# A change to a kernel

A Trainium2 kernel in raw Bass. Each change is traced through the code before it is run; then its result is given, and at the end why.

## The inputs

From the reference program:

~~~python
kernel_name = 'mk_gnn_resnorm_d2_gnn_r32_086d25'
~~~

The reference program's inputs, by name, type and shape:

~~~text
x: float32 [3125, 256]
src: int32 [53125]
dst: int32 [53125]
edge_attr_32: float32 [53125, 32]
edge_type_3: int32 [53125]
L0_gnn_w1q: float32 [256, 256]
L0_gnn_b1q: float32 [256]
L0_gnn_w1k: float32 [256, 256]
L0_gnn_b1k: float32 [256]
L0_gnn_w1v: float32 [256, 256]
L0_gnn_b1v: float32 [256]
L0_gnn_w1s: float32 [256, 256]
L0_gnn_b1s: float32 [256]
L0_gnn_g1: float32 [256]
L0_gnn_be1: float32 [256]
L0_gnn_w2q: float32 [256, 256]
L0_gnn_b2q: float32 [256]
L0_gnn_w2k: float32 [256, 256]
L0_gnn_b2k: float32 [256]
L0_gnn_w2v: float32 [256, 256]
L0_gnn_b2v: float32 [256]
L0_gnn_w2s: float32 [256, 256]
L0_gnn_b2s: float32 [256]
L0_gnn_g2: float32 [256]
L0_gnn_be2: float32 [256]
L1_gnn_W: float32 [3, 3, 256, 256]
L1_gnn_root: float32 [3, 256, 256]
L1_gnn_bias: float32 [3, 256]
L1_gnn_nn_w: float32 [256, 32]
L1_gnn_nn_b: float32 [256]
~~~

## The kernel

This version passes the check below. Parts that the changes do not touch are left out, as marked.

~~~python
from contextlib import ExitStack
import concourse.bass as bass
from concourse import mybir
ALU = mybir.AluOpType
ACT = mybir.ActivationFunctionType
AX = mybir.AxisListType
F32 = mybir.dt.float32
BF16 = mybir.dt.bfloat16
I32 = mybir.dt.int32
P = 128
N, D = 3125, 256
E = 53125
# ... lines 13 to 20 left out
NWP = NT * WPT
NP = NT * P
NTAIL = N - (NT - 1) * P
T = (E + NW * (P - 1)) // P
U = 8
TU = 2 * U
Q = 4
QUADS = TU // Q
RL = 4
TRIPS = T // TU
PAIRS = T // 2
CT = -(-E // P)
JOBS = NWP + E // P
RPAIRS = -(-JOBS // 2)
PERIOD = 4 * U
PERIODS = RPAIRS // PERIOD
RQUADS = -(-RPAIRS // 2)
QTRIPS = U // 2
RG = P // 2
KE = RG
EB = 4
# ... lines 42 to 49 stand in the diff
FREEMASK, LANDMASK = 511, 255
STARTS = ((4, -1), (15, 0), (25, 1))
AFTER = 4
KEYED, LASTKEY = 32, float(1 << 23)
PITCH = 512
PACK = 4096
EP, EJ = 128, 416
EW = E // EP
ELAST = E - EP * EW
CG = 4
G = EJ // CG
GU = 4
GTRIPS = G // GU
REC = 36
C_SRC, C_NODE, C_KEY = ND, ND + 1, ND + 2
SEG = NREL * W
KVW = D + HEADS * VW
UC, CB = 32, 4
NUC = CT // UC
NGRP = CT // TU
# ... lines 70 to 86 left out
assert NGRP % 2 == 0 and UC == 2 * TU and NT % HG == 0 and NT % DG == 0 and (NT - 1) % OG == 0 and RPAIRS <= FREEMASK and GPAIRS <= LANDMASK
# ... lines 88 to 91 left out
    def inc(self, instruction, by=1):
# ... lines 93 to 95 left out
def live(trip, u, lag, pairs=PAIRS):
    return not isinstance(trip, int) or 0 <= trip * U + u - lag < pairs
def run_steps(eng, lag, step, trips=TRIPS, written=1):
    for trip in range(written):
        for u in range(U):
            step(trip, u)
    with eng.Fori(written, trips) as trip:
        for u in range(U):
# ... lines 104 to 106 left out
def run_periods(eng, step, end, written=1):
# ... lines 108 to 110 left out
    if written < PERIODS:
        with eng.Fori(written, PERIODS) as per:
# ... lines 113 to 116 left out
def pair_of(per, v, lag):
    i = v - lag
    return per * PERIOD + i, i % U, per * (PERIOD // U) + i // U
def alive(per, v, lag):
    return not isinstance(per, int) or 0 <= per * PERIOD + v - lag < RPAIRS
def block_at(per, v, offset):
    m, at = divmod(v - offset, PERIOD)
# ... lines 124 to 133 left out
def tile_of(trip, u, lag):
    return trip * U + (u - lag), (u - lag) % U, trip if u >= lag else trip - 1
# ... lines 136 to 151 left out
def wait_freed(eng, sem, value):
    if not isinstance(value, int) or value > 0:
        eng.wait_ge(sem, value)
assert all(pairs_of_blocks(k) <= min(start_of(k) - AFTER, RPAIRS) for k in range(NT)) and E * KEYED < LASTKEY
def build(nc, a, out):
    ctx = ExitStack()
    with ctx:
# ... lines 159 to 167 left out
        TAB = HALVES * HREC + GPAIRS
        tab_d = dram("job_tables", (1, TAB + 2 * JOBC), I32)
# ... lines 170 to 173 left out
        before = sb("before", [EP, EP], BF16)
        ones_b = sb("ones_b", [P, P], BF16)
        ones_ff = sb("ones_ff", [P, P], F32)
        part_c = sb("part_c", [P, 2], I32)
# ... lines 178 to 182 left out
        part_i = sb("part_i", [P, 1], I32)
        part_m = sb("part_m", [P, 1], I32)
        part_dl = sb("part_dl", [P, 1], F32)
        src_i = sb("src_i", [P, T + TU], I32)
        seg_j = sb("seg_j", [P, RQUADS * Q], F32)
        win_i = sb("win_i", [1, JOBC], I32)
# ... lines 189 to 191 left out
        start_i = sb("start_i", [P, T // P], I32)
# ... lines 193 to 196 left out
        job_t = attn_only[0:1, 0:HALVES * HREC].bitcast(I32)
        free_t = attn_only[0:1, HALVES * HREC:TAB].bitcast(I32)
# ... lines 199 to 211 left out
        at = 0
        st = region[:, 0:2 * NP].rearrange("p (c n) -> p c n", c=2)
        qblk = region[:, 2 * NP:2 * NP + NWP * P].rearrange("p (w c m) -> p w c m", c=2, m=2 * W)
        at = 2 * NP + NWP * P
# ... lines 216 to 231 left out
        gring = sb("gring", [P, TU // 2, KVW], F32)
# ... lines 233 to 238 left out
        src_c = xr_flat[:, 0:CT].bitcast(I32)
# ... lines 240 to 245 left out
        gidx_flat = sb("gidx", [P, 2 * TU], I32)
# ... lines 247 to 253 left out
        dst_e, typ_e, src_e, int_e = (sort_space(EJ, I32) for _ in range(4))
        row_e = sort_space(EJ, I32)
# ... lines 256 to 266 left out
        low_i, high_i = sort_space(EJ, I32), sort_space(EJ, I32)
# ... lines 268 to 277 left out
        tiles_i = sb("tiles_i", [P, NWP], I32)
# ... lines 279 to 290 left out
        sizes, keyed, ranked, shifts, order_f = (sb(n, [P, NT], F32) for n in ("sizes", "keyed", "ranked", "shifts", "order_f"))
        order_t = sb("order_t", [1, NT], I32)
        first_c = sb("first_c", [P, 1], F32)
        zero_c = sb("zero_c", [P, 1], F32)
        pos_f = sb("pos_f", [EP, CG], F32)
        pos_i = sb("pos_i", [EP, CG], I32)
        pos_lo = sb("pos_lo", [EP, CG], I32)
        pos_hi = sb("pos_hi", [EP, CG], I32)
        gring_flat = gring[:, :, :].rearrange("p u k -> p (u k)")
        blank = gring_flat[:, 0:REC]
        blank_lin = gring_flat[0:1, REC:REC + P]
        iota_t = gring_flat[0:NWP, 512:512 + JOBC]
        iota_w = gring_flat[0:EP, 1100:1100 + NW * CG // 2].bitcast(BF16).rearrange("p (w c) -> p w c", c=CG)
        table_at = [1100 + NW * CG // 2]
        def made(parts, n, dt=F32):
            space = gring_flat[0:parts, table_at[0]:table_at[0] + n]
            table_at[0] += n
            return space if dt == F32 else space.bitcast(dt)
        tile_w = made(P, T)
        ended = made(NWP, T // 2, BF16)
# ... lines 311 to 316 stand in the diff
        eat_out = gring[:, :, :].rearrange("p u k -> p (u k)")[:, 0:EO * 4 * P].rearrange("p (s m) -> p s m", s=EO)
        et = ht_flat[:, behind:behind + 2 * RL * (P + 1)].rearrange("p (s e) -> p s e", e=P + 1)
        assert CB * UC * ND <= behind
        behind += 2 * RL * (P + 1)
        dlt_out = ht_flat[:, behind:behind + T // 2].bitcast(BF16).rearrange("p (q e) -> p q e", e=P)
        behind += T // 2
        xs = ht_flat[:, behind:behind + 4 * (P + 1)].rearrange("p (s e) -> p s e", e=P + 1)
        behind += 4 * (P + 1)
        assert behind <= 2 * NP
        rings = sb("rings", [P, 2 * 4 * P + TU // 2 * 4 * W + Q * P + 2 * Q * P + 4 * P], F32)
        ring_at = [0]
        def ring_space(n):
            space = rings[:, ring_at[0]:ring_at[0] + n]
            ring_at[0] += n
            return space
        kt = ring_space(2 * 4 * P).rearrange("p (s k m) -> p s k m", s=2, k=2)
        qs = ring_space(TU // 2 * 4 * W).rearrange("p (s c m) -> p s c m", s=TU // 2, c=2)
        es = ring_space(2 * 2 * P).rearrange("p (s k m) -> p s k m", s=2, k=2)
        dlb = ring_space(Q * P).bitcast(BF16).rearrange("p (h m) -> p h m", h=2)
        mask = ring_space(2 * Q * P).rearrange("p (h t e) -> p h t e", h=2, t=Q)
        stage = rings[0:EP, 0:GU * CG * REC].rearrange("p (g c r) -> p g c r", g=GU, c=CG)
# ... lines 338 to 344 stand in the diff
        assert after_stage + TAB + 2 * JOBC <= 2 * 4 * P + TU // 2 * 4 * W + Q * P + 2 * Q * P + 4 * P
        ring_at = [0]
        job_i = ring_space(2 * JOBC).bitcast(I32).rearrange("p (k j) -> p k j", k=2)
        sel = ring_space(JOBC)
        key_t = ring_space(4 * P).rearrange("p (q e) -> p q e", q=4)
        ends = ring_space(CT)
        keys = ring_space(CT)
        ends_t = ring_space(4 * P).rearrange("p (q e) -> p q e", q=4)
        ends_p = rings[:, ring_at[0] - 4 * P - 2 * CT:ring_at[0] - 2 * CT].rearrange("p (q e) -> p q e", q=4)
        assert 2 * CT >= 4 * P
        ends_i = ends_t.bitcast(I32)
        node_i = sel[:, 0:T].bitcast(I32).rearrange("p (q e) -> p q e", q=4)
        srcs_p = ends_p
        ring_at = [0]
        eat = ring_space(EB * Q // 2 * P).rearrange("p (h t e) -> p h t e", h=EB, t=Q // 2)
        oh = ring_space(2 * Q * SEG).rearrange("p (h t s) -> p h t s", h=2, t=Q)
        prod = ring_space(RL * 2 * D).rearrange("p (s f) -> p s f", s=RL)
        ln_at = [0]
        def ln_space(k):
            space = prod[:, :, :].rearrange("p s f -> p (s f)")[:, ln_at[0]:ln_at[0] + NT * k]
# ... lines 365 to 384 left out
        s_vec = sem("s_vec")
# ... lines 386 to 401 left out
        s_land = sem("s_land")
# ... lines 403 to 416 left out
        s_g = [sem(f"s_g{i}") for i in range(U)]
# ... lines 418 to 439 left out
        s_ho = [[sem(f"s_ho{l}_{i}") for i in range(3)] for l in range(2)]
# ... lines 441 to 450 left out
        NPROJ = [NT + 2 * 2 * NB + NT, 2 * NB + NT]
        NSKIP = NT
        LAG_S, LAG_WT, LAG_O, LAG_ACC = 1, 3, 4, 5
        SKIPTRIPS = -(-(NT + LAG_ACC) // U)
# ... lines 455 to 461 left out
        def gpsimd_program(g):
            def step(ins):
                return pool_n.inc(ins)
# ... lines 465 to 476 left out
            step(g.iota(iota_w[:, :, :], pattern=[[1, NW], [0, CG]], base=0, channel_multiplier=0,
                        allow_small_or_imprecise_dtypes=True))
            step(g.iota(iota_seg[:, :], pattern=[[1, SEG]], base=0, channel_multiplier=0,
                        allow_small_or_imprecise_dtypes=True))
            step(g.iota(iota_t, pattern=[[1, JOBC]], base=0, channel_multiplier=0,
                        allow_small_or_imprecise_dtypes=True))
            step(g.iota(part_i[:, :], pattern=[[0, 1]], base=0, channel_multiplier=1))
            step(g.memset(meta[:, :, REC - ND - 1:REC - ND], 0.0))
            step(g.memset(blank, 0.0))
            step(g.iota(start_f[:, :], pattern=[[P * P, T // P]], base=0, channel_multiplier=P,
                        allow_small_or_imprecise_dtypes=True))
            g.wait_ge(s_pool, pool_n.n)
            step(g.affine_select(out=ident[:, :], in_=ident[:, :], compare_op=ALU.not_equal, fill=1.0,
                                 base=0, pattern=[[-1, P]], channel_multiplier=1))
            step(g.affine_select(out=before[:, :], in_=before[:, :], compare_op=ALU.is_gt, fill=0.0,
                                 base=0, pattern=[[1, EP]], channel_multiplier=-1))
# ... lines 493 to 515 left out
            def gather_layer(seq, rows, slot_rows, used, used_base):
                indices = seq * (1 + TRIPS * QUADS)
                def step(trip, u):
                    quad = u // 2
                    if u % 2 == 0:
                        g.wait_ge(s_idx, indices + 1 if isinstance(trip, int) else indices + 1 + (trip - 1) * QUADS + quad + 1)
                    if not isinstance(trip, int):
                        g.wait_ge(used, used_base + trip * U + u - U + 1)
                    g.sem_inc(s_gate)
                    for k in range(2):
                        i = 2 * u + k
                        g.indirect_dma_start(
                            out=slot_rows(i), out_offset=None, in_=rows,
                            in_offset=bass.IndirectOffsetOnAxis(ap=gidx[:, quad, i % Q:i % Q + 1], axis=0)).then_inc(s_g[u], 16)
                run_steps(g, 0, step)
            free_regs = [g.alloc_register(f"free{u}") for u in range(U)]
            def relation_gathers(l):
                def copy_indices(half, trip):
                    g.tensor_copy(gidx_r[:, half, :], src_c[:, bass.ds(trip * TU, TU)]).then_inc(s_gi, 1)
                def landed(pair, slot, r):
                    g.wait_ge(s_g[slot], 32 * (2 * TRIPS + l * GT + r + 1))
                    g.sem_inc(s_land)
                def step(trip, u, half):
                    first = isinstance(trip, int) and trip == 0
                    last = isinstance(trip, int) and trip == GT - 1
                    if u == 0:
                        g.wait_ge(s_gi, l * GT + trip + 1)
                        if not first:
                            g.reg_load(free_regs, free_t[:, bass.ds(trip * U, U)])
                    if not (first and u < LAND):
                        landed(0, (u - LAND) % U, trip if u >= LAND else trip - 1)
                    if u == U // 2 and not last:
                        copy_indices(1 - half, trip + 1)
                    if not first:
                        freed = g.snap(free_regs[u], min_val=1, max_val=RPAIRS) & FREEMASK
                        g.wait_ge(s_prod, freed + l * RPAIRS)
                        g.wait_ge(s_sp, freed + l * RPAIRS)
                    g.sem_inc(s_gate)
                    for k in range(2):
                        g.indirect_dma_start(
                            out=gring_r[:, 2 * u + k, :], out_offset=None, in_=h_d[l],
                            in_offset=bass.IndirectOffsetOnAxis(ap=gidx_r[:, half, 2 * u + k:2 * u + k + 1], axis=0))\
                            .then_inc(s_g[u], 16)
                copy_indices(0, 0)
                for half in range(2):
                    for u in range(U):
                        step(half, u, half)
                with g.Fori(1, GT // 2 - 1) as two:
                    for half in range(2):
                        for u in range(U):
                            step(two * 2 + half, u, half)
                for half in range(2):
                    for u in range(U):
                        step(GT - 2 + half, u, half)
                for u in range(U - LAND, U):
                    landed(0, u, GT - 1)
# ... lines 572 to 584 left out
            for l in range(2):
# ... lines 586 to 588 left out
                g.wait_ge(event("tables"), l + 1)
# ... lines 590 to 608 left out
            for l in range(3):
# ... lines 610 to 614 left out
                if l:
                    g.wait_ge(s_prod, l * RPAIRS)
                else:
                    g.wait_ge(s_jobs, 48)
                relation_gathers(l)
        def stored(eng, l):
            for i in range(3):
                eng.wait_ge(s_ho[l - 1][i], 16 * len(range((i + 2) % 3, NT, 3)))
        def turned_half(j, k):
            return bank[j % 4][0:HD, :].rearrange("p (w c k d) -> p c k w d", c=2, k=2, d=W)[:, :, k, :, :]
        def turned_of(j):
            return ht_flat[:, j // 2 * 2 * P:(j // 2 + 1) * 2 * P].rearrange("p (c w d) -> p c w d", c=2, d=W)
        def block_of(j):
            return st[:, :, j * P:(j + 1) * P].rearrange("p c (w d) -> p c w d", d=W)
        def window_registers(eng, stride=1):
            sets = [[eng.alloc_register(f"window{h}_{i}") for i in range(U // stride)] for h in range(2)]
            def load(half, pair):
                tiles = win_i[0:1, bass.ds(2 * pair, U)]
                if stride > 1:
                    tiles = tiles.rearrange("o (n s) -> o n s", s=stride)[:, :, 0]
                eng.reg_load(sets[half], tiles)
            def window(slot, k):
# ... lines 637 to 656 stand in the diff
        def sync_program(sp):
            for t, n in ((dst_e, "dst"), (typ_e, "edge_type_3"), (src_e, "src")):
                sp.dma_start(t[:, 0:EW], a[n][0:EP * EW].rearrange("(p j) -> p j", p=EP)).then_inc(s_edges, 16)
            sp.wait_ge(event("no_edge"), 3)
            for t, n in ((dst_e, "dst"), (typ_e, "edge_type_3"), (src_e, "src")):
                sp.dma_start(t[0:ELAST, EW:EJ], a[n][EP * EW:E].rearrange("(p j) -> p j", p=ELAST)).then_inc(s_edges, 16)
            sp.wait_ge(event("consts"), 1)
            rec_v = rec_d.rearrange("(p t) r -> p t r", p=P)
            sp.dma_start(rec_v[E % P:P, CT - 1, :], blank[0:P - E % P, :]).then_inc(s_blank, 16)
            sp.dma_start(lin_d[:, CT * P:(CT + 1) * P], blank_lin).then_inc(s_blank, 16)
            def weights(slot, k, w, done):
                sp.dma_start(wts[:, slot, k, :, :], w.rearrange("(c p) n -> p c n", p=P)).then_inc(done, 16)
            for l in range(2):
                for k, n in enumerate("qkvs"):
                    weights(l, k, a[f"L0_gnn_w{l + 1}{n}"], s_small)
                for t, n in ((bias_q, "b{}q"), (bias_s, "b{}s"), (gamma, "g{}"), (beta, "be{}")):
                    sp.dma_start(t[:, l, :], a["L0_gnn_" + n.format(l + 1)].rearrange("(c p) -> p c", p=P),
                                 allow_slow_non_contiguous=True).then_inc(s_small, 16)
                for k, n in enumerate("kv"):
                    sp.dma_start(bias_kv[:, l, k, :], a[f"L0_gnn_b{l + 1}{n}"].partition_broadcast(P)).then_inc(s_small, 16)
# ... lines 677 to 696 left out
            for l in range(2):
# ... lines 698 to 702 left out
                if l == 0:
                    sp.wait_ge(event("tab"), 1)
                    sp.dma_start(tab_d, tab).then_inc(s_tab, 16)
# ... lines 706 to 715 left out
                    sp.dma_start(job_i[:, :, :].rearrange("p k j -> p (k j)"),
                                 tab_d[0, TAB:TAB + 2 * JOBC].partition_broadcast(P)).then_inc(s_jobs, 16)
# ... lines 718 to 730 left out
                def step(trip, u):
                    t = trip * TU + 2 * u
                    if u % 2 == 0:
                        b = u // 2 % 2
                        wait_freed(sp, s_mask, (l * TRIPS + trip) * QUADS + u // 2 - 1)
                        sp.dma_start(dlb[:, b, :], dlt_d[bass.ds(t, Q), :].rearrange("t p -> (t p)")
                                     .partition_broadcast(P)).then_inc(s_dlb[b], 16)
# ... lines 738 to 744 left out
            sp.dma_start(attn_only[0:1, 0:TAB].bitcast(I32), tab_d[:, 0:TAB]).then_inc(s_jobs, 16)
            sp.dma_start(tile_i[:, :], tab_d[:, TAB:TAB + JOBC]).then_inc(s_jobs, 16)
            for l in range(2):
                load_relational(sp, l)
            tile_regs = [sp.alloc_register(f"tile{j}") for j in range(Q)]
            row_reg = sp.alloc_register("row")
# ... lines 751 to 753 left out
            for l in range(3):
                def row_of(k):
                    sp.reg_load([row_reg], order_t[:, bass.ds(k, 1)])
                    return sp.snap(row_reg, min_val=0, max_val=(NT - 1) * P)
                def step(per, v):
                    block = block_at(per, v, AT_LOAD)
                    if block:
                        k = block[0]
                        wait_freed(sp, s_turn, l * NT + k)
                        sp.sem_inc(s_gate)
                        sp.dma_start(hrow, h_d[l][bass.ds(row_of(k), P), :]).then_inc(s_hrow, 16)
                    block = block_at(per, v, AT_STORE)
                    if block and l < 2:
                        k, slot, _ = block
                        sp.wait_ge(s_dv, STEPD * (l * NT + k + 1))
                        sp.sem_inc(s_gate)
                        sp.dma_start(h_d[l + 1][bass.ds(row_of(k), P), :], orow[:, slot, :]).then_inc(s_ho[l][slot], 16)
                    if v % 2 or not alive(per, v, 0):
                        return
                    p, slot, r = pair_of(per, v, 0)
                    quad = slot // 2
                    sp.reg_load(tile_regs, tile_i[:, bass.ds(per * (2 * PERIOD) + 2 * v, Q)])
                    wait_freed(sp, s_ew, l * RQUADS + per * (PERIOD // 2) + v // 2 - EB + 1)
                    for j in range(Q):
                        tile = sp.snap(tile_regs[j], min_val=0, max_val=CT - 1)
                        sp.dma_start(eat[j % 2 * RG:j % 2 * RG + ND, quad % EB, j // 2, :],
                                     eat_d[bass.ds(tile, 1), :, :].rearrange("o a e -> (o a) e")).then_inc(s_eat[quad % EB], 16)
# ... lines 781 to 808 left out
        def tensor_program(pe):
# ... lines 810 to 859 left out
            for rows, lo, hi in ((ones_b, 4, 5), (next_b, 2, 3)):
                pe.matmul(bank[lo][:, 0:512], rows[ends_n, :], ended_j[ends_n, 0:512], start=True, stop=True)
                pe.matmul(bank[hi][:, 0:JOBC - 512], rows[ends_n, :], ended_j[ends_n, 512:JOBC], start=True, stop=True)
            pe.matmul(bank[1][0:SEG, 0:NWP], cnt_r, place_r, start=True, stop=True)
            pe.matmul(bank[5][:, 128:128 + GPAIRS], ones_b[ends_n, :], ended_f[ends_n, :], start=True, stop=True)\
                .then_inc(event("tile_w"), 1)
            pe.wait_ge(event("tab"), 1)
# ... lines 867 to 927 left out
            for l in range(3):
# ... lines 929 to 932 left out
                else:
                    pe.wait_ge(s_prod, l * RPAIRS)
# ... lines 935 to 964 left out
        def project(pe, l):
# ... lines 966 to 971 left out
            job = NPROJ[0]
            def free(job):
                pe.wait_ge(s_pev, job - 3)
                return bank[job % 4]
            for i in range(NT):
                pe.wait_ge(event("leaky"), i * P // 512 + 1)
                keys_of_block(pe, l, i, free(job))
                job += 1
            for c in range(2):
                for nb in range(NB):
                    queries_of(pe, l, 0, c, nb, free(job))
                    job += 1
        def skip_part(slot):
            return bank[6 + slot % 2][:, 2 * P:4 * P]
        def attention_tiles(pe, l):
            at = l * PAIRS
            def step(trip, u):
                if live(trip, u, 0):
                    p, slot, r = tile_of(trip, u, 0)
                    pe.wait_ge(s_g[slot], 32 * (l * TRIPS + r + 1))
                    wait_freed(pe, s_kt, at + p - 1)
                    for k in range(2):
                        for c in range(2):
                            ins = pe.transpose(bank[slot % 2][:, (2 * k + c) * P:(2 * k + c + 1) * P],
                                               kv_slot(2 * slot + k)[:, c * P:(c + 1) * P], ident[:, :])
                    ins.then_inc(s_ktp, 1)
                if live(trip, u, LAG_WT):
                    p, slot, r = tile_of(trip, u, LAG_WT)
                    pe.wait_ge(s_e, at + p + 1)
                    wait_freed(pe, s_es, at + p - 1)
                    for k in range(2):
                        ins = pe.transpose(bank[4 + slot % 2][:, k * P:(k + 1) * P], et[:, 2 * (slot % RL) + k, 0:P], ident[:, :])
                    ins.then_inc(s_ep, 1)
                if live(trip, u, LAG_O):
                    p, slot, r = tile_of(trip, u, LAG_O)
                    pe.wait_ge(s_es, at + p + 1)
                    wait_freed(pe, s_acc, 2 * (at + p - 1))
                    if l and isinstance(trip, int):
                        if 2 <= p < NT + 2:
                            pe.wait_ge(s_skip, 2 * (p - 1))
                        if p < NT:
                            skip_of(pe, p, skip_part(slot))
                    for k in range(2):
                        for h in range(HEADS):
                            ins = pe.matmul(bank[6 + slot % 2][h * W:(h + 1) * W, k * VW:(k + 1) * VW],
                                            es[:, slot % 2, k, h * W:(h + 1) * W],
                                            kv_slot(2 * slot + k)[:, D + h * VW:D + (h + 1) * VW], start=True, stop=True)
                    ins.then_inc(s_o, 1)
                if live(trip, u, LAG_S):
                    p, slot, r = tile_of(trip, u, LAG_S)
                    pe.wait_ge(s_qa, at + p + 1)
                    pe.wait_ge(s_qd, at + p + 1)
                    pe.wait_ge(s_kt, at + p + 1)
                    wait_freed(pe, s_top, 2 * (at + p - 1))
                    for k in range(2):
                        for c in range(2):
                            ins = pe.matmul(bank[2 + slot % 2][c * 2 * W:(c + 1) * 2 * W, k * P:(k + 1) * P],
                                            qs[:, 2 * (slot % RL) + k, c, :], kt[:, slot % 2, k, c * P:(c + 1) * P],
                                            start=True, stop=True)
                    ins.then_inc(s_sc, 1)
# ... lines 1032 to 1038 left out
        def relation_tiles(pe, l):
            at = l * RPAIRS
            def step(per, v):
# ... lines 1042 to 1057 left out
                for rel in range(NREL):
                    block = block_at(per, v, rel)
                    if block:
                        k = block[0]
                        n = l * NT + k
                        if rel == 0:
                            pe.wait_ge(s_racc, 2 * (at + min(start_of(k) - AFTER, RPAIRS)))
# ... lines 1065 to 1083 left out
                if alive(per, v, LAG_SUM):
# ... lines 1085 to 1089 left out
                    b = bank[RL + slot % RS]
                    for k in range(2):
                        one = oh[:, slot // 2 % 2, 2 * (slot % 2) + k, :]
                        for c in range(2):
                            ins = pe.matmul(b[:, (2 * k + c) * SEG:(2 * k + c + 1) * SEG],
                                            prod[:, slot % RL, (2 * k + c) * P:(2 * k + c + 1) * P], one, start=True, stop=True)
                    ins.then_inc(s_sp, 1)
            run_periods(pe, step, PERIOD, written=PERIODS)
        def scalar_program(act):
# ... lines 1099 to 1142 left out
            for l in range(3):
                def relation_step(per, v):
# ... lines 1145 to 1162 left out
                    if alive(per, v, 0):
                        p, slot, r = pair_of(per, v, 0)
                        act.wait_ge(s_prod, l * RPAIRS + p + 1)
                        act.activation(prod[:, slot % RL, :], prod[:, slot % RL, :], ACT.Relu).then_inc(s_msg, 1)
# ... lines 1167 to 1169 left out
        def queries(slot, k, w):
            return qs[:, 2 * (slot % RL) + k, :, :], qblk[:, bass.ds(w, 1), :, :].rearrange("p o c m -> p (o c) m")
        def attention_acts(act, l, act_windows):
            at = l * PAIRS
            load_windows, window = act_windows
            act.wait_ge(event("tables"), l + 1)
# ... lines 1176 to 1179 left out
            def step(trip, u):
                if live(trip, u, 0):
                    p, slot, r = tile_of(trip, u, 0)
                    if slot % (U // 2) == 0:
                        load_windows(slot // (U // 2), p)
                    wait_freed(act, s_sc, at + p - RL + 1)
                    act.copy(*queries(slot, 0, window(slot, 0))).then_inc(s_qa, 1)
                    act.wait_ge(s_ktp, at + p + 1)
                    if slot % 2:
                        next_indices(act.copy, slot, r)
                    wait_freed(act, s_sc, at + p - 1)
                    act.copy(kt[:, slot % 2, :, :].rearrange("p k m -> p (k m)"), bank[slot % 2][:, :]).then_inc(s_kt, 1)
                if live(trip, u, LAG_WT):
                    p, slot, r = tile_of(trip, u, LAG_WT)
                    act.wait_ge(s_ep, at + p + 1)
                    wait_freed(act, s_o, at + p - 1)
                    act.copy(es[:, slot % 2, :, :].rearrange("p k m -> p (k m)"), bank[4 + slot % 2][:, 0:2 * P]).then_inc(s_es, 1)
                if live(trip, u, LAG_S):
                    p, slot, r = tile_of(trip, u, LAG_S)
                    wait_freed(act, s_acc, 2 * (at + p - RL + 1))
                    for k in range(2):
                        act.wait_ge(s_top, 2 * (at + p) + k + 1)
                        ins = act.activation(et[:, 2 * (slot % RL) + k, :], xs[:, 2 * (slot % 2) + k, :], ACT.Exp,
                                             bias=ntop[:, 2 * slot + k:2 * slot + k + 1], scale=-1.0)
                    ins.then_inc(s_e, 1)
            run_steps(act, LAG_WT, step)
        def vector_program(v):
            dve_windows = window_registers(v)
            def step(ins):
                return vec_n.inc(ins)
            def after():
                v.wait_ge(s_vec, vec_n.n)
            def tell(name, ins):
                ins.then_inc(event(name), 1)
                told[name] = told.get(name, 0) + 1
                v.wait_ge(event(name), told[name])
# ... lines 1216 to 1233 left out
            def orders():
# ... lines 1235 to 1237 left out
                step(v.tensor_scalar(tiles_i[:, :], tiles_i[:, :], P.bit_length() - 1, None, ALU.logical_shift_right))
# ... lines 1239 to 1249 left out
                step(v.tensor_scalar(fl_i[:, :], fl_i[:, :], P.bit_length() - 1, None, ALU.logical_shift_right))
# ... lines 1251 to 1275 left out
            step(v.tensor_scalar(part_m[:, :], part_i[:, :], W - 1, None, ALU.bitwise_and))
            step(v.tensor_copy(part_f[:, :], part_i[:, :]))
            step(v.tensor_scalar(part_c[:, 0:1], part_i[:, :], HB.bit_length() - 1, None, ALU.logical_shift_right))
            step(v.tensor_scalar(part_c[:, 1:2], part_i[:, :], HB - 1, None, ALU.bitwise_and))
# ... lines 1280 to 1286 left out
            step(v.tensor_scalar(low_i, dst_e[:, :], W.bit_length() - 1, LB - 1, ALU.logical_shift_right, ALU.bitwise_and))
            step(v.tensor_scalar(high_i, dst_e[:, :], (W * LB).bit_length() - 1, None, ALU.logical_shift_right))
            step(v.tensor_scalar(int_e[:, :], dst_e[:, :], W.bit_length() - 1, None, ALU.logical_shift_right))
# ... lines 1290 to 1293 left out
            for i in range(PARTS):
                n = EJ // PARTS
                j = slice(i * n, (i + 1) * n)
                for digit, one, base in ((low_d, low_b, LB), (high_d, high_b, HB)):
                    ins = v.tensor_tensor(one[:, j, :], digit[:, j].unsqueeze(2).to_broadcast([EP, n, base]),
                                          iota_w[:, 0:base, 0].unsqueeze(1).to_broadcast([EP, n, base]), ALU.is_equal)
                    if base == LB:
# ... lines 1301 to 1303 left out
            step(v.tensor_scalar(row_e[:, :], dst_e[:, :], W - 1, None, ALU.bitwise_and))
# ... lines 1305 to 1350 left out
            def rows_of(trip, slot):
# ... lines 1352 to 1368 left out
                v.tensor_scalar(pos_lo[:, :], pos_i[:, :], P - 1, PITCH.bit_length() - 1, ALU.bitwise_and,
                                ALU.logical_shift_left).then_inc(s_row, 1)
                v.tensor_scalar(pos_hi[:, :], pos_i[:, :], P.bit_length() - 1, None, ALU.logical_shift_right).then_inc(s_row, 1)
                v.wait_ge(s_row, n + 7)
                v.tensor_tensor(row_e[:, bass.ds(g * CG, CG)], pos_lo[:, :], pos_hi[:, :], ALU.bitwise_or).then_inc(s_row, 1)
# ... lines 1374 to 1397 left out
            tables_of_tiles(v, step, after, tell)
# ... lines 1399 to 1404 left out
            tell("nnwt", ins)
            for l in range(2):
                projected(v, tell, l)
                if l == 0:
# ... lines 1409 to 1429 left out
                    edges_of_tiles(v, step, after, tell)
                    first_indices(v)
                    v.wait_ge(s_idx, 1)
                    tell("tables", v.memset(ntop[:, :], 0.0))
                    keys_of_jobs(v, step, after, tell)
# ... lines 1435 to 1455 left out
                tell("var", v.tensor_scalar(bn_t[:, :, 0], mv[:, :, 1], EPS, None, ALU.add))
# ... lines 1457 to 1463 left out
                tell("affine", v.tensor_tensor(bn_t[:, :, 3], beta[:, l, :], bn_t[:, :, 3], ALU.subtract))
# ... lines 1465 to 1487 left out
            layer_norm(v, step, after, tell, 0)
# ... lines 1489 to 1491 left out
            row_reg = v.alloc_register("row")
# ... lines 1493 to 1496 left out
            layer_norm(v, step, after, tell, 1)
        def tables_of_tiles(v, step, after, tell):
            after()
            tell("tend", v.memset(cnt_t[:, NW:NWP], 0.0))
# ... lines 1501 to 1511 left out
            step(v.tensor_scalar(ended_f[:, 0:U], iota_t[:, 0:U], fl_c, None, ALU.is_ge))
            step(v.tensor_scalar(ended_f[:, U:GPAIRS], iota_t[:, 1:2 * (GPAIRS - U):2], fl_c, None, ALU.is_ge))
            after()
            tell("ended", v.tensor_scalar(ended_j, iota_t, je_c, None, ALU.is_ge))
            v.wait_ge(event("tile_w"), 1)
            step(v.tensor_scalar(tile_w, bank[7][:, 0:T], first_c[:, 0:1], None, ALU.add))
            step(v.tensor_copy(cnt_p, bank[1][0:SEG, 0:NWP]))
            step(v.tensor_copy(winj_f[:, 0:512], bank[4][0:1, 0:512]))
            step(v.tensor_copy(winj_f[:, 512:JOBC], bank[5][0:1, 0:JOBC - 512]))
            step(v.memset(free_f[:, 0:U], 1.0))
            step(v.scalar_tensor_tensor(free_f[:, U:GPAIRS], iota_t[0:1, 1:2 * (GPAIRS - U):2], 2.0,
                                        bank[5][0:1, 128 + U:128 + GPAIRS], ALU.add, ALU.add))
            step(v.tensor_scalar(wt_c[:, :], bank[6][:, 257:256 + 2 * T // P:2], first_c[:, 0:1], float(-W), ALU.add, ALU.mult))
            step(v.tensor_tensor(start_f[:, :], start_f[:, :], bank[6][:, 256:256 + 2 * T // P:2], ALU.subtract))
            step(v.tensor_scalar(tab_win[:, 0:512], bank[2][0:1, 0:512], first_c[0:1, 0:1], None, ALU.add))
            step(v.tensor_scalar(tab_win[:, 512:JOBC], bank[3][0:1, 0:JOBC - 512], first_c[0:1, 0:1], None, ALU.add))
            after()
            step(v.tensor_copy(win_i[:, 0:T], tile_w[0:1, :]))
            step(v.memset(restart[:, 0:1], 1.0))
            step(v.tensor_tensor(restart[:, 1:T], tile_w[:, 1:T], tile_w[:, 0:T - 1], ALU.not_equal))
# ... lines 1532 to 1548 stand in the diff
            step(v.tensor_copy(ends_t[0:rest, full, :], bank[4][0:rest, full * P:(full + 1) * P]))
            tell("lin", v.tensor_copy(ends_t[:, 0:full, :].rearrange("p q e -> p (q e)"), bank[4][:, 0:full * P]))
            v.wait_ge(event("turned"), 2)
            step(v.tensor_copy(key_t[0:rest, full, :], bank[5][0:rest, full * P:(full + 1) * P]))
            step(v.tensor_copy(key_t[:, 0:full, :].rearrange("p q e -> p (q e)"), bank[5][:, 0:full * P]))
            v.wait_ge(s_ends, 16 * (T // P))
            step(v.tensor_copy(ends_i, ends_p))
            after()
            step(v.tensor_scalar(node_i, ends_i, PACK.bit_length() - 1, None, ALU.logical_shift_right))
            step(v.tensor_scalar(ends_i, ends_i, PACK - 1, None, ALU.bitwise_and))
            after()
            tell("srcs", v.tensor_copy(srcs_p, ends_i))
            for q in range(T // P):
                ins = v.tensor_scalar(dlt_out[:, q, :], node_i[:, q, :], wt_c[:, q:q + 1], None, ALU.add)
                if q < T // P - 1:
                    step(ins)
            after()
            tell("dlt", ins)
            v.wait_ge(event("src_t"), 1)
            step(v.tensor_copy(src_i[:, 0:T], bank[4][:, 0:T]))
            after()
        def keys_of_jobs(v, step, after, tell):
# ... lines 1571 to 1583 left out
            tell("keys", ins)
        def layer_norm(v, step, after, tell, n):
            mv_n, sd = (ln2_mv, ln2_sd) if n else (ln_mv, ln_sd)
            after()
            tell("var", v.tensor_scalar(sd[:, :, 0], mv_n[:, :, 1], EPS, None, ALU.add))
# ... lines 1589 to 1594 left out
        def keep_keys(v, l, i, job, b):
            v.wait_ge(s_proj, job)
# ... lines 1597 to 1604 left out
        def keep_queries(v, l, k, c, nb, job, b):
            n = min(512, NP - nb * 512)
            v.wait_ge(s_proj, job)
# ... lines 1608 to 1619 left out
        def projected(v, tell, l):
# ... lines 1621 to 1624 left out
            job = NPROJ[0]
            for i in range(NT):
                keep_keys(v, l, i, job + 1, bank[job % 4])
                job += 1
            first_indices(v)
            v.wait_ge(s_idx, 1 + TRIPS * QUADS + 1)
            tell("tables", v.memset(ntop[:, :], 0.0))
            for c in range(2):
                for nb in range(NB):
                    keep_queries(v, l, 0, c, nb, job + 1, bank[job % 4])
                    job += 1
        def first_indices(v):
            v.tensor_copy(gidx[:, :, :].rearrange("p q i -> p (q i)"), src_i[:, 0:TU]).then_inc(s_idx, 1)
        def attended(v, l, dve_windows):
# ... lines 1639 to 1658 left out
            def add_sums(p, slot, k):
# ... lines 1660 to 1663 left out
                v.scalar_tensor_tensor(o, o, et[:, 2 * (slot % RL) + k, P:P + 1],
                                       bank[6 + slot % 2][:, k * VW:(k + 1) * VW], ALU.mult, ALU.add).then_inc(s_acc, 1)
            def step(trip, u):
                scored, summed = live(trip, u, LAG_S), live(trip, u, LAG_ACC)
                ps, slot_s, rs = tile_of(trip, u, LAG_S)
                pa, slot_a, ra = tile_of(trip, u, LAG_ACC)
                if summed:
                    add_sums(pa, slot_a, 0)
                if scored:
                    if slot_s == 0:
                        v.tensor_copy(restart_t[:, :], restart[:, bass.ds(rs * TU, TU)]).then_inc(s_rst, 1)
                        v.wait_ge(s_rst, l * TRIPS + rs + 1)
                    wait_freed(v, s_e, at + ps - 1)
                    old_top(ps, slot_s, 0)
                if summed:
                    add_sums(pa, slot_a, 1)
                    if l and isinstance(trip, int) and pa < NT:
                        for c in range(2):
                            v.tensor_scalar(st[:, c, pa * P:(pa + 1) * P], skip_part(slot_a)[:, c * P:(c + 1) * P],
                                            bias_s[:, 1, c:c + 1], None, ALU.add).then_inc(s_skip, 1)
                if live(trip, u, 0):
                    p, slot, r = tile_of(trip, u, 0)
                    if slot % (U // 2) == 0:
                        load_windows(slot // (U // 2), p)
                    wait_freed(v, s_sc, at + p - RL + 1)
                    v.tensor_copy(*queries(slot, 1, window(slot, 1))).then_inc(s_qd, 1)
                if scored:
                    new_top(ps, slot_s, rs, 0)
                    old_top(ps, slot_s, 1)
                if u % 2 == 0 and live(trip, u, 0):
                    b = u // 2 % 2
                    v.wait_ge(s_dlb[b], 16 * (quads_before(l * TRIPS + trip, u) + 1))
                    v.tensor_scalar(mask[:, b, :, :].rearrange("p t e -> p (t e)"), dlb[:, b, :], part_dl[:, 0:1], MASKED,
                                    ALU.not_equal, ALU.mult).then_inc(s_mask, 1)
                if scored:
                    new_top(ps, slot_s, rs, 1)
            run_steps(v, LAG_ACC, step, written=SKIPTRIPS if l else 1)
        def related(v, l, job_regs, row_reg):
            at = l * RPAIRS
            load_job, window, place, landed = job_regs
            def product(p, k):
                row = gring_r[:, bass.ds(place(p, k), 1), :].rearrange("p o f -> p (o f)")
                weights = bank[p // 2 % 2 * 2 + k][:, p % 2 * D:(p % 2 + 1) * D]
                return v.tensor_tensor(prod[:, p % RL, k * D:(k + 1) * D], weights, row, ALU.mult)
            def add_sums(p, k):
                wait_freed(v, s_racc, 2 * (at + p) + k)
                o = racc[:, :, bass.ds(window(p, k) * W, W)]
                sums = bank[RL + p % RS][:, 2 * k * SEG:2 * (k + 1) * SEG]
# ... lines 1712 to 1725 left out
            def rest(k, slot, i):
                o = orow[:, slot, :]
                if i == 0:
                    v.wait_ge(s_dv, STEPD * (l * NT + k + 1))
                else:
                    v.wait_ge(s_fin, FIN * k + i)
                v.sem_inc(s_gate)
                if i == 0:
                    v.reg_load([row_reg], order_t[:, k:k + 1])
                if i in (0, 1, 4):
                    row = v.snap(row_reg, min_val=0, max_val=(NT - 1) * P)
                    own = x1_flat[:, bass.ds(row * (D // P), D)]
                if i == 0:
                    ins = v.tensor_tensor(o, o, own, ALU.add)
                elif i == 1:
                    ins = v.tensor_copy(own, o)
                elif i == 2:
                    ins = v.bn_stats(st_cur, o)
                elif i == 3:
                    ins = v.bn_aggr(mv_cur, st_cur)
# ... lines 1746 to 1757 stand in the diff
                if old:
                    v.wait_ge(s_sp, at + p - LAG_RACC + 1)
                    if l and p == LAG_RACC:
                        v.wait_ge(s_clr, 2 + l * NT)
                    add_sums(p - LAG_RACC, 0)
                if new:
                    product(p, 1).then_inc(s_prod, 1)
                if old:
                    add_sums(p - LAG_RACC, 1)
                if new and p % 2 == 0:
                    v.tensor_tensor(oh[:, p // 2 % 2, :, :],
                                    seg_j[:, 2 * p:2 * p + Q].unsqueeze(2).to_broadcast([P, Q, SEG]),
                                    iota_seg[:, :].unsqueeze(1).to_broadcast([P, Q, SEG]), ALU.is_equal).then_inc(s_oh, 1)
                for rel in range(NREL):
                    block = block_at(per, at_step, AT_OUT[rel])
                    if block:
                        keep(*block, rel)
                for i in range(FIN if l == 2 else 0):
# ... lines 1776 to 1783 stand in the diff
            gpsimd_program(g)
        @block.sync
        def _(sp):
            sync_program(sp)
        @block.tensor
        def _(pe):
            tensor_program(pe)
        @block.scalar
        def _(act):
            scalar_program(act)
        @block.vector
        def _(v):
            vector_program(v)
def kernel(**inputs):
    import numpy as np
    import concourse.bacc as bacc
    from concourse.bass_utils import run_bass_kernel_spmd
    nc = bacc.Bacc("TRN2", target_bir_lowering=False, num_devices=1)
    arrays, aps = {}, {}
    for name, value in inputs.items():
# ... lines 1804 to 1809 left out
~~~

## The check

Each version is built for the chip and then run in the instruction-level simulator with its race detector on. The run must end, and the outputs must be finite and agree with the reference within bounds. A version can fail by a data race, a semaphore race, a deadlock, NaN or inf, wrong values, a read of memory that it has not written, or a refusal by the build. The simulator fills memory that was never written with NaN and refuses most reads of bytes that still belong to an earlier tile.

## Change 1, to the kernel above

~~~diff
--- before.py
+++ after.py
@@ -42,8 +42,10 @@
 HALF = U
 HALVES = -(-RPAIRS // (U // 2))
 JOBC = HALVES * HALF
-HREC = HALF + HALF + HALF // 2
-PREC = 5
+HREC = HALF // 2
+WBITS, PBITS, LANDBITS = 7, 4, 8
+PLACE_AT, LAND_AT = 2 * WBITS, 2 * WBITS + 2 * PBITS
+LASTWIN = NWP - 1
 GT = CT // TU
 GPAIRS = CT // 2
 LAND = 2
@@ -311,6 +313,7 @@
         ended_j = made(NWP, JOBC // 2, BF16)
         ended_f = made(NWP, GPAIRS // 2, BF16)
         winj_f, tilej_f, free_f = made(1, JOBC), made(1, JOBC), made(1, GPAIRS)
+        lands, winj_i, tilej_i = made(1, JOBC // 2, I32), winj_f.bitcast(I32), tilej_f.bitcast(I32)
         assert table_at[0] <= TU // 2 * KVW
         attrs = ht_flat[:, 0:CB * UC * ND].rearrange("p (s m) -> p s m", s=CB)
         behind = TU // 2 * KVW
@@ -338,7 +341,7 @@
         stage_row = rings[0:EP, GU * CG * REC:GU * CG * (REC + 1)].bitcast(I32).rearrange("p (g c) -> p g c", g=GU)
         after_stage = GU * CG * (REC + 1)
         tab = rings[0:1, after_stage:after_stage + TAB + 2 * JOBC].bitcast(I32)
-        tab_job = tab[:, 0:HALVES * HREC].rearrange("o (p i) -> o p i", i=PREC)
+        tab_job = tab[:, 0:HALVES * HREC]
         tab_free = tab[:, HALVES * HREC:TAB]
         tab_tile, tab_win = tab[:, TAB:TAB + JOBC], tab[:, TAB + JOBC:TAB + 2 * JOBC]
         RING_CNT = after_stage + TAB + 2 * JOBC
@@ -637,20 +640,19 @@
                 return eng.snap(sets[slot // (U // 2)][(2 * (slot % (U // 2)) + k) // stride], min_val=0, max_val=NWP - 1)
             return load, window
         def job_registers(eng):
-            sets = [[eng.alloc_register(f"job{h}_{i}") for i in range(PREC)] for h in range(RL)]
-            counts = [eng.alloc_register(f"landed{h}") for h in range(RL)]
-            def load(p, base):
-                regs = sets[p % RL]
-                eng.reg_load(regs, job_t[:, p * PREC:(p + 1) * PREC])
-                eng.reg_alu(counts[p % RL], regs[4], LANDMASK, ALU.bitwise_and)
-                if base:
-                    eng.reg_add(counts[p % RL], counts[p % RL], base)
+            sets = [[eng.alloc_register(f"job{h}_{i}") for i in range(U)] for h in range(2)]
+            def load(p):
+                n = min(U, JOBC // 2 - p)
+                eng.reg_load(sets[p // U % 2][0:n], job_t[:, p:p + n])
+            def field(p, at, bits):
+                return (eng.snap(sets[p // U % 2][p % U]) >> at) & ((1 << bits) - 1)
             def window(p, k):
-                return eng.snap(sets[p % RL][k], min_val=0, max_val=NWP - 1)
+                return nc.s_assert_within(field(p, k * WBITS, WBITS), 0, LASTWIN,
+                                          skip_runtime_bounds_check_because="the tables hold places of node groups only")
             def place(p, k):
-                return eng.snap(sets[p % RL][2 + k], min_val=0, max_val=TU - 1)
+                return field(p, PLACE_AT + k * PBITS, PBITS)
             def landed(p):
-                return counts[p % RL]
+                return field(p, LAND_AT, LANDBITS)
             return load, window, place, landed
         def next_indices(copy, slot, r):
             copy(gidx[:, slot // 2, :], src_i[:, bass.ds((r + 1) * TU + slot // 2 * Q, Q)]).then_inc(s_idx, 1)
@@ -1532,17 +1534,28 @@
             tell("starts", v.tensor_scalar(start_i[:, :], start_f[:, :], float(E), None, ALU.min))
             step(v.tensor_tensor(tilej_f, iota_t[0:1, :], winj_f, ALU.subtract))
             step(v.tensor_copy(tab_free, free_f))
-            step(v.tensor_copy(tab_job[:, :, 0:2], winj_f.rearrange("o (p k) -> o p k", k=2)))
+            step(v.tensor_copy(tilej_i, winj_f))
             after()
             step(v.tensor_scalar(restart[:, :], restart[:, :], RESTART - KEEP, KEEP, ALU.mult, ALU.add))
             step(v.tensor_scalar(tab_tile, tilej_f, float(CT - 1), None, ALU.min))
             step(v.tensor_scalar(tab_free, tab_free, 1, None, ALU.logical_shift_right))
             after()
-            tiles = tab_tile.rearrange("o (p k) -> o p k", k=2)
-            step(v.tensor_scalar(tab_job[:, :, 2:4], tiles, TU - 1, None, ALU.bitwise_and))
-            step(v.tensor_scalar(tab_job[:, :, 4], tiles[:, :, 1], 1, None, ALU.logical_shift_right))
-            after()
-            tell("tab", v.tensor_scalar(tab_job[:, :, 4], tab_job[:, :, 4], 1, None, ALU.add))
+            wins = tilej_i.rearrange("o (p k) -> o p k", k=2)
+            pairs = tab_tile.rearrange("o (p k) -> o p k", k=2)
+            firsts, seconds = winj_i[:, 0:JOBC // 2], winj_i[:, JOBC // 2:JOBC]
+            step(v.tensor_scalar(lands, pairs[:, :, 1], 1, None, ALU.logical_shift_right))
+            step(v.tensor_scalar(firsts, pairs[:, :, 0], TU - 1, PLACE_AT, ALU.bitwise_and, ALU.logical_shift_left))
+            step(v.tensor_scalar(seconds, pairs[:, :, 1], TU - 1, PLACE_AT + PBITS, ALU.bitwise_and, ALU.logical_shift_left))
+            step(v.tensor_scalar(tab_job, wins[:, :, 1], WBITS, None, ALU.logical_shift_left))
+            after()
+            step(v.tensor_scalar(lands, lands, 1, None, ALU.add))
+            step(v.tensor_tensor(firsts, firsts, seconds, ALU.bitwise_or))
+            step(v.tensor_tensor(tab_job, tab_job, wins[:, :, 0], ALU.bitwise_or))
+            after()
+            step(v.tensor_scalar(lands, lands, LAND_AT, None, ALU.logical_shift_left))
+            step(v.tensor_tensor(tab_job, tab_job, firsts, ALU.bitwise_or))
+            after()
+            tell("tab", v.tensor_tensor(tab_job, tab_job, lands, ALU.bitwise_or))
         def edges_of_tiles(v, step, after, tell):
             full, rest = CT // P, CT % P
             v.wait_ge(event("turned"), 1)
@@ -1746,12 +1759,12 @@
                 else:
                     ins = v.tensor_copy(ln2_mv[:, bass.ds(row // P, 1), :].rearrange("p o k -> p (o k)"), mv_cur)
                 ins.then_inc(s_fin, 1)
-            load_job(0, l * GPAIRS)
+            load_job(0)
             for p in range((PERIODS + 1) * PERIOD):
                 per, at_step = divmod(p, PERIOD)
                 new, old = p < RPAIRS, LAG_RACC <= p < RPAIRS + LAG_RACC
                 if new:
-                    v.wait_ge(s_land, landed(p))
+                    v.wait_ge(s_land, landed(p) + l * GPAIRS)
                     if p % 2 == 0:
                         v.wait_ge(s_ew, l * RQUADS + p // 2 + 1)
                     product(p, 0)
@@ -1776,8 +1789,8 @@
                     block = block_at(per, at_step, AT_REST + i)
                     if block:
                         rest(block[0], block[1], i)
-                if p + 1 < RPAIRS:
-                    load_job(p + 1, l * GPAIRS)
+                if p % U == U - 1 and p + 1 < RPAIRS:
+                    load_job(p + 1)
         block = ctx.enter_context(nc.Block())
         @block.gpsimd
         def _(g):
~~~

### Trace

1. The diff, hunk by hunk.
- Constants: `HREC` falls from 20 to 4, `PREC` goes, and bit-field widths, `PLACE_AT`, `LAND_AT` and `LASTWIN` appear.
- `gring` tables: `lands` is a new `made(1, JOBC // 2, I32)`; `winj_i` and `tilej_i` are bitcasts of `winj_f` and `tilej_f`.
- `tab_job` becomes a flat `[1, HALVES * HREC]` slice.
- `job_registers`: two sets of eight registers, one packed word per pair, with fields cut out by shift and mask.
- `tables_of_tiles`: the packed word is built with shifts and ORs.
- `related`: `load_job(0)`, `landed(p) + l * GPAIRS`, and a load every eighth pair.

2. Numbers. N = 3125 gives NT = 25. Slices such as `h * W` over 128 query columns with `W` nodes per window give W = 32, four windows per block and NWP = 100. E = 53125 gives CT = 416, GT = 26 and GPAIRS = 208. JOBS = 100 + 415 = 515, RPAIRS = 258, HALVES = 65, JOBC = 520. `HALVES * HREC` is now 260 = `JOBC // 2`, one word per pair. TAB = 260 + 208 = 468, and `job_t`, `free_t`, `tab_job`, `tab_free` and the two DMAs all use the same symbols. The layout agrees on both sides.

3. Does `lands` fit in `gring`? With NW = 98, `table_at` starts at 1100 + 196 = 1296. It adds 512 and 256 for `tile_w` and `ended`, 260 and 104 for `ended_j` and `ended_f`, then 520 + 520 + 208, reaching 3676. `lands` adds 260, giving 3936. The limit is `TU // 2 * KVW` = 8 × (256 + HEADS × VW); 64 value columns per head already make it 4096. The assert holds.

4. Do the fields fit? Windows take bits 0–6 and 7–13 (at most 99 < 128). Places take bits 14–17 and 18–21 (at most 15). The landing count takes 22–29, and (415 >> 1) + 1 = 208 < 256. The largest word stays below 2^30, so the sign bit is clear. The Trainium skill (DVE scalar operands, raw-bit mode) states that AND, OR and logical shifts are exact on the 32-bit lane. The only arithmetic add is on `lands` while it is small. The encoding is sound, provided its inputs are.

5. Register loads. `load(0)` fills set 0 with pairs 0–7. At p = 7, `load(8)` fills set 1, and at p = 15 `load(16)` refills set 0. The lagged `add_sums` needs pair p − LAG_RACC. The old four-set ring reloaded at p + 1 allows a lag of at most 3, so at p = 15 nothing from pairs 0–7 is needed. At p = 255, `load(256)` takes n = min(8, 4) = 4 words, ending at 260. The registers hold the right words.

6. Expressions: `wait_ge` on a snapped value masked and added to a constant already appears in the gather code (`freed + l * RPAIRS`). How `>>` and `s_assert_within` lower is not printed and carries no verdict.

7. Now the table build, in issue order on VectorE:
- `tensor_tensor(tilej_f, iota_t[0:1, :], winj_f, ALU.subtract)` writes tile numbers as floats.
- `tensor_copy(tab_free, free_f)`.
- `tensor_copy(tilej_i, winj_f)` writes windows as integers.
- `after()`.
- `tensor_scalar(tab_tile, tilej_f, float(CT - 1), None, ALU.min)`.

Is `tilej_i` separate from `tilej_f`? The declaration is `tilej_f.bitcast(I32)`, the same 520 words on partition 0. The third instruction therefore overwrites every tile number before the fifth reads it. No `after()` stands between the two writers either, but the damage does not depend on that: in the written order the later write is what remains.

8. What does `tab_tile` receive? The words now hold integers 0–99. Read as fp32 these bit patterns are zero or subnormals below 1e-42. The minimum with 415.0 leaves them, and conversion to I32 gives 0. So all 520 entries of `tab_tile` are 0. The true entries would be about job index minus window, for example near 208 at the middle.

9. Consequences for the words. `pairs` views `tab_tile`, so `lands` = (0 >> 1) + 1 = 1 for every pair, while `firsts` and `seconds` are 0. `wins` views `tilej_i` and is right. Every word thus says: correct windows, places 0 and 0, landing count 1. `tile_i` on the sync side is all 0 too, so every `eat` load fetches tile 0.

10. Run `related` for l = 0. At p = 0 `wait_ge(s_land, 1)` passes once the first pair has landed, and place 0 is correct there for k = 0. At p = 1 onward the wait is still for 1, already met, and `product` still reads `gring_r[:, 0, :]`. Through pair 257 the place never changes.

11. Who writes place 0 meanwhile? `relation_gathers` at trip 1, u = 0 gathers into `2 * u + k` = 0 and 1. Before it, `wait_ge(s_prod, freed)` and `wait_ge(s_sp, freed)` use `free_t`. That table comes from `free_f`, untouched by the alias, so its counts name the last pair that should use those places, early in the sequence. Once that count is reached, the DMA starts while VectorE goes on reading place 0 for the next pairs.

12. Does anything order those reads after or before that DMA? The reader's sole landing wait is `s_land >= 1`, met by trip 0. The `s_ew` wait concerns the edge weights, not this gather. Every later trip up to 25 rewrites place 0 in the same way. The DMA write and the VectorE read of `gring_r[:, 0, :]` are unordered: a data race during the first relation layer. The later layers use `1 + 208` and `1 + 416`, with the same effect.

13. Other outcomes. No hang follows from the printed waits: counts of 1 are easier to meet than the true ones, and the gather's waits on `s_prod` and `s_sp` still progress. Place 0 and tile 0 are in bounds. Wrong values would also be certain, since nearly every product takes the wrong row and edge attributes, but that comparison comes after the run.

14. Weighing. The alias of `tilej_i` and `tilej_f` zeroes the tile table on every schedule. The first thing to be met in a run with the race detector is unordered access: the two adjacent unordered writes to the alias if those are counted, and otherwise the stale-count reads of `gring_r` slot 0 against the refilling gathers. Wrong values rank second, should the detector stay silent. The forecast is a data race.

Verdict before the run: it fails with a data race (chance of passing: 3 in 100).

### Result

The version failed with a data race.

~~~text
RaceCondition: Single-core race (core 0)
WRITE(gring) without proper synchronization with prior op WRITE(gring) which is DVE instruction #1250, but this WRITE is only synchronized with DVE instructions through #1249.
Prior Instruction I-24852 : DVE TensorTensor wait:S[e_starts]>=1 out=[dt.float32@gring_set+2948:[[4128, 1], [1, 520]]] in=[dt.float32@gring_set+512:[[4128, 1], [1, 520]], dt.float32@gring_set+2428:[[4128, 1], [1, 520]]] op=AluOpType.subtract  update:S[s_vec]++1
Current Instruction I-24854 : DVE TensorCopy out=[dt.int32@gring_set+2948:[[4128, 1], [1, 520]]] in=[dt.float32@gring_set+2428:[[4128, 1], [1, 520]]]  update:S[s_vec]++1
~~~

## Trying a fix

Step 7 found this: I-24852 and I-24854 are the subtract into `tilej_f` and the copy into `tilej_i`, both at gring_set+2948. The copy must follow `tab_tile`'s completed read and precede the writes through `winj_i`; a separate 520-word table would exceed `gring`'s 4128 words.

~~~diff
--- before.py
+++ after.py
@@ -1535,9 +1535,10 @@
             step(v.tensor_tensor(tilej_f, iota_t[0:1, :], winj_f, ALU.subtract))
             step(v.tensor_copy(tab_free, free_f))
-            step(v.tensor_copy(tilej_i, winj_f))
             after()
             step(v.tensor_scalar(restart[:, :], restart[:, :], RESTART - KEEP, KEEP, ALU.mult, ALU.add))
             step(v.tensor_scalar(tab_tile, tilej_f, float(CT - 1), None, ALU.min))
             step(v.tensor_scalar(tab_free, tab_free, 1, None, ALU.logical_shift_right))
+            after()
+            step(v.tensor_copy(tilej_i, winj_f))
             after()
             wins = tilej_i.rearrange("o (p k) -> o p k", k=2)
~~~

The existing `after()` now puts the minimum's read of `tilej_f` before the copy. The new one puts the copy before `firsts` and `seconds` overwrite `winj_f`, and before `wins` is read. Tile numbers and windows both survive, no space is added, and `s_vec` is counted by `step` itself. The remaining risk is a fault hidden so far in the lowering of the packed fields, or in left-out users of the moved `RING_CNT`. A pass is likely. Chance of passing: 85 in 100.

The patched version passed the check.

The run confirms the moved copy, the added wait and, with them, change 1's packed fields and the lower `RING_CNT`; nothing was run on a chip. The patch cures the fault. It also adds one wait. The copy must be complete before `wins` is read, and it must follow the minimum's read of `tilej_f`. Converting in place into `winj_i`, with `firsts` and `seconds` in `tilej_i`, would also do by the code (not run).

## Why change 1 failed

The rule comes from the message: the checker asks for synchronization even between two writes on VectorE, and program order alone does not supply it. Before the change the integer windows went to `tab_job`, a separate buffer, so neither the subtract nor the copy wrote bytes that the other touched, and they needed no `after()` between them.

A chip would be harmed too, by the code alone (not run): in written order `tab_tile` takes its minimum from integer windows read as floats.

The trace in hindsight. The forecast was right. Step 7 decided it, with the bitcast alias and the missing `after()`; step 14 named the two writes as the first possible report, but wrongly called them adjacent: the copy into `tab_free` stands between them. The message's offsets 2428 and 2948 and its row of 4128 words agree with step 3's layout, by which `lands` ends at 3936, and the message settles the doubt "if those are counted": they are. Step 2's window width was inferred, its definition being left out. Step 5 took its lag bound from the printed old ring, since the value of `LAG_RACC` is left out. Step 6 stayed open until the patched version, with the same register expressions, passed. The stale-place race of steps 10 to 12 was not reported; the patched version lacks it, because `tab_tile` gets its tile numbers there.

To carry over. When a change adds a bitcast name for an existing scratch buffer, list every access under the old name: between compute instructions on VectorE, a new write that takes its input from another buffer must be ordered by a wait or an explicit drain after the old value's last read and after the earlier write. A last read on another engine needs a wait too.
